# A change to a kernel

A Trainium2 kernel in Tile for eight cores. Each change is traced through the code before it is run; then its result is given, and at the end why.

## The inputs

From the reference program:

~~~python
kernel_name = 'mk_decoder_postln_d1_seqx_r8_1b9ce9'
~~~

The reference program's inputs, by name, type and shape, before any split over the cores:

~~~text
x: bfloat16 [32, 64, 512]
ctx_4096: bfloat16 [32, 64, 512]
mask_BxSxS2_ff1: bfloat16 [32, 64, 64]
L0_attn_Wq: bfloat16 [512, 512]
L0_attn_bq: bfloat16 [512]
L0_attn_Wk: bfloat16 [512, 512]
L0_attn_bk: bfloat16 [512]
L0_attn_Wv: bfloat16 [512, 512]
L0_attn_bv: bfloat16 [512]
L0_attn_Wo: bfloat16 [512, 512]
L0_attn_bo: bfloat16 [512]
L0_xattn_wq: bfloat16 [512, 4096]
L0_xattn_wk: bfloat16 [512, 1024]
L0_xattn_wv: bfloat16 [512, 1024]
L0_xattn_wo: bfloat16 [4096, 512]
L0_ffn_gate_w: bfloat16 [16, 512]
L0_ffn_bias: bfloat16 [16]
L0_ffn_Wg: bfloat16 [16, 256, 512]
L0_ffn_Wu: bfloat16 [16, 256, 512]
L0_ffn_Wd: bfloat16 [16, 512, 256]
L0_ffn_Sg: bfloat16 [256, 512]
L0_ffn_Su: bfloat16 [256, 512]
L0_ffn_Sd: bfloat16 [512, 256]
~~~

## The kernel

This version passes the check below.

~~~python
import math
from contextlib import nullcontext
import numpy as np
import ml_dtypes
import concourse.bass as bass
import concourse.tile as tile
from concourse import mybir
BF = mybir.dt.bfloat16
F32 = mybir.dt.float32
AF = mybir.ActivationFunctionType
ALU = mybir.AluOpType
AX = mybir.AxisListType
ALL = [list(range(8))]
CORES = ("core_a", "core_b", "hbm")
NEG = -1e30
EPS = 1e-5
def input_shard_spec():
    s = (CORES, None, None)
    return {
        "x": s,
        "ctx_4096": s,
        "mask_BxSxS2_ff1": s,
        "L0_ffn_Wg": s,
        "L0_ffn_Wu": s,
        "L0_ffn_Wd": s,
    }
def _tables():
    bf = ml_dtypes.bfloat16
    ident = np.eye(128, dtype=np.float32)
    q = np.arange(128)[:, None] % 64
    k = np.arange(64)[None, :]
    causal = np.where(k <= q, 0.0, NEG).astype(np.float32)
    inv = 1.0 / 10000.0 ** (np.arange(0, 128, 2, dtype=np.float32) / 128)
    ang = inv[:, None].astype(np.float32) * np.arange(64, dtype=np.float32)[None, :]
    cos = np.concatenate([np.cos(ang)] * 2, 0)
    sin = np.concatenate([np.sin(ang)] * 2, 0)
    cb = np.concatenate([ident, causal, cos, -sin, sin], 1).astype(bf)
    par = (np.arange(128) // 16) % 2
    cf = np.concatenate([ident, (par == 0)[:, None], (par == 1)[:, None]], 1).astype(np.float32)
    return cb, cf
def bc(ap, dim, n):
    ap = ap.unsqueeze(dim)
    sh = list(ap.shape)
    sh[dim] = n
    return ap.broadcast_to(sh)
def kernel(tc, ins, outs):
    nc = tc.nc
    ins = {k: v[tuple(slice(None) for _ in v.shape)] for k, v in ins.items()}
    outs = [o[tuple(slice(None) for _ in o.shape)] for o in outs]
    V, S, P, G = nc.vector, nc.scalar, nc.tensor, nc.gpsimd
    cbn, cfn = _tables()
    cb_d = nc.inline_tensor(cbn, "const_bf")
    cf_d = nc.inline_tensor(cfn, "const_f32")
    KB = 1024
    ET = mybir.EngineType
    with (
        tc.sbuf_pool(name="big", bufs=1) as big,
        tc.sbuf_pool(name="cst", bufs=1) as cst,
        tc.sbuf_pool(name="act", bufs=1) as act,
        tc.sbuf_pool(name="wk", bufs=2) as wkp,
        tc.psum_pool(name="ps", bufs=8) as psp,
    ):
        def ps(name="b", dt=F32):
            return psp.tile([128, 512] if dt == F32 else [128, 1024], dt, tag="ps", name=name)
        warm = big.tile([128, 512], BF, offset=96 * KB, name="warm")
        V.memset(warm[:], 1.0)
        wp = ps("warm")
        for _ in range(9):
            P.matmul(wp[:], warm[:, 0:128], warm[:], start=True, stop=True)
        xf = ins["x"].flatten_outer_dims()
        cxf = ins["ctx_4096"].flatten_outer_dims()
        cb = cst.tile([128, 384], BF, name="cb")
        nc.scalar.dma_start(out=cb[:], in_=cb_d[:, :])
        ident = cb[:, 0:128]
        causal = cb[:, 128:192]
        cosT = cb[:, 192:256]
        sinT = cb[:, 256:384].rearrange("p (a k) -> p a k", a=2)
        wT = {}
        for i, nm in enumerate(("q", "k", "v", "o")):
            wT[nm] = big.tile([128, 4, 512], BF, offset=i * 4 * KB, name="wT_" + nm)
        xT = big.tile([128, 4, 256], BF, offset=84 * KB, name="xT")
        cT = big.tile([128, 4, 256], BF, offset=86 * KB, name="cT")
        def tload(dst, src):
            nc.sync.dma_start_transpose(dst, src)
        tload(wT["q"][:], ins["L0_attn_Wq"])
        bqk = cst.tile([128, 128], BF, name="bqk")
        G.memset(bqk[:], 0.0)
        nc.scalar.dma_start(out=bqk[0:4, :], in_=ins["L0_attn_bq"].rearrange("(o p) -> o p", p=128))
        tload(xT[:], xf)
        nc.scalar.dma_start(out=bqk[4:8, :], in_=ins["L0_attn_bk"].rearrange("(o p) -> o p", p=128))
        tload(wT["k"][:], ins["L0_attn_Wk"])
        cf = cst.tile([128, 130], F32, name="cf")
        nc.scalar.dma_start(out=cf[:], in_=cf_d[:, :])
        tload(wT["v"][:], ins["L0_attn_Wv"])
        bvb = cst.tile([128, 512], BF, name="bvb")
        nc.scalar.dma_start(out=bvb[:], in_=ins["L0_attn_bv"].partition_broadcast(128))
        tload(cT[:], cxf)
        wk = big.tile([128, 4, 1024], BF, offset=24 * KB, name="wk")
        nc.sync.dma_start(out=wk[:], in_=ins["L0_xattn_wk"].rearrange("(c p) n -> p c n", p=128))
        tload(wT["o"][:], ins["L0_attn_Wo"])
        wv = big.tile([128, 4, 1024], BF, offset=32 * KB, name="wv")
        nc.sync.dma_start(out=wv[:], in_=ins["L0_xattn_wv"].rearrange("(c p) n -> p c n", p=128))
        mk = act.tile([128, 2, 64], BF, name="mk")
        nc.sync.dma_start(
            out=mk[:], in_=ins["mask_BxSxS2_ff1"].flatten_outer_dims().rearrange("(t p) k -> p t k", p=128)
        )
        xn = big.tile([128, 2, 512], BF, offset=80 * KB, name="xn")
        nc.sync.dma_start(out=xn[:], in_=xf.rearrange("(t p) d -> p t d", p=128))
        bob = cst.tile([128, 512], BF, tag="bob", name="bob")
        nc.sync.dma_start(out=bob[:], in_=ins["L0_attn_bo"].partition_broadcast(128))
        ebb = cst.tile([128, 16], BF, name="ebb")
        nc.sync.dma_start(out=ebb[:], in_=ins["L0_ffn_bias"].partition_broadcast(128))
        wq = []
        wqd = ins["L0_xattn_wq"].rearrange("(c p) n -> p c n", p=128)
        for g, off in enumerate((48, 56, 64, 72)):
            wq.append(big.tile([128, 4, 1024], BF, offset=off * KB, name=f"wq{g}"))
        def load_wq(g):
            nc.sync.dma_start(out=wq[g][:], in_=wqd[:, :, g * 1024:(g + 1) * 1024])
        wod = ins["L0_xattn_wo"].rearrange("(h p) d -> p h d", p=128)
        wos = [big.tile([128, 16, 512], BF, offset=96 * KB, name="wo0"), None]
        def load_wo(i):
            if i:
                wos[1] = big.tile([128, 16, 512], BF, offset=112 * KB, name="wo1")
            nc.sync.dma_start(out=wos[i][:], in_=wod[:, i * 16:(i + 1) * 16, :])
        myT = big.tile([128, 2, 3, 1024], BF, offset=134 * KB, name="myT")
        moe = [None, None]
        shw = big.tile([128, 3, 1024], BF, offset=128 * KB, name="shw")
        def cpv(out, in_):
            nc.any.tensor_copy(out, in_)
        def cps(out, in_):
            nc.any.tensor_copy(out, in_)
        evn = [0]
        def alt(out, in_):
            evn[0] += 1
            (cpv if evn[0] % 2 else cps)(out, in_)
        xres = act.tile([128, 2, 512], F32, name="xres")
        x1 = xres
        x2 = xres
        x1T = act.tile([128, 2, 4, 128], BF, name="x1T")
        x2T = x1T
        mh = cst.tile([128, 1], F32, name="mh")
        bcol = cst.tile([128, 8], F32, name="bcol")
        def ln_stats(src):
            st = wkp.tile([128, 6], F32, tag="st", name="st")
            V.bn_stats(st[:], src)
            mv = wkp.tile([128, 2], F32, tag="mv", name="mv")
            V.bn_aggr(mv[:], st[:])
            ve = wkp.tile([128, 1], F32, tag="ve", name="ve")
            V.tensor_scalar(ve[:], mv[:, 1:2], EPS, None, ALU.add)
            rs = wkp.tile([128, 1], F32, tag="rs", name="rs")
            G.tensor_tensor(rs[:], ve[:], mh[:], ALU.pow)
            return mv, rs
        SA = [dict(), dict()]
        so = lambda t, off: int((112 + 7.5 * t + off) * KB)
        def s_q(t):
            d = SA[t]
            qps = ps("qps")
            P.matmul(qps[:].rearrange("p (o k) -> p o k", o=4), bqk[:], bc(ident[:, 0:4], 2, 128),
                     start=True, stop=False, skip_group_check=True)
            for o in range(4):
                for c in range(4):
                    P.matmul(qps[:, o * 128:(o + 1) * 128], wT["q"][:, c, o * 128:(o + 1) * 128],
                             xT[:, c, t * 128:(t + 1) * 128], start=False, stop=(c == 3), skip_group_check=True)
            d["qT"] = qT = big.tile([128, 4, 128], BF, offset=so(t, 0), name=f"qT{t}")
            S.copy(qT[:], qps[:].rearrange("p (o k) -> p o k", o=4))
        def s_k(t):
            d = SA[t]
            kps = ps("kps")
            P.matmul(kps[:].rearrange("p (o k) -> p o k", o=4), bqk[:], bc(ident[:, 4:8], 2, 128),
                     start=True, stop=False, skip_group_check=True)
            for o in range(4):
                for c in range(4):
                    P.matmul(kps[:, o * 128:(o + 1) * 128], wT["k"][:, c, o * 128:(o + 1) * 128],
                             xT[:, c, t * 128:(t + 1) * 128], start=False, stop=(c == 3), skip_group_check=True)
            d["kEO"] = kEO = big.tile([128, 4, 2, 2, 64], BF, offset=so(t, 2), name=f"kEO{t}")
            for pr in range(2):
                S.activation(kEO[:, :, :, pr, :], kps[:].rearrange("p (o h k) -> p o h k", o=4, h=2), AF.Copy,
                             scale=cf[:, 128 + pr:129 + pr])
        def s_v(t):
            d = SA[t]
            vps = ps("vps")
            for c in range(4):
                P.matmul(vps[:], xT[:, c, t * 128:(t + 1) * 128], wT["v"][:, c, :], start=(c == 0), stop=(c == 3))
            Va = d["Va"] = big.tile([128, 32, 17], BF, offset=so(t, 4), name=f"Va{t}")
            G.memset(Va[:, :, 16:17], 1.0)
            V.tensor_tensor(Va[:, :, 0:16], vps[:].rearrange("p (h d) -> p h d", d=16),
                            bvb[:].rearrange("p (h d) -> p h d", d=16), ALU.add)
        def s_sc(t, mm):
            d = SA[t]
            if mm == 0:
                d["Pm"] = big.tile([128, 4, 8, 64], BF, offset=(40 + 4 * t) * KB, name=f"Pm{t}")
                d["mx"] = wkp.tile([128, 4, 8], F32, tag="mx", name="mx")
            qT, kEO, Pm, mx = d["qT"], d["kEO"], d["Pm"], d["mx"]
            sc = {}
            for m in (2 * mm, 2 * mm + 1):
                sc[m] = ps("sc")
                P.matmul(sc[m][:].rearrange("p (h k) -> p h k", k=64), ident, bc(causal, 1, 8),
                         start=True, stop=False, skip_group_check=True)
            for c in range(4):
                for hb in range(2):
                    for m in sc:
                        P.matmul(sc[m][hb * 64:(hb + 1) * 64, c * 128:(c + 1) * 128],
                                 qT[32 * m:32 * m + 32, c, hb * 64:(hb + 1) * 64],
                                 kEO[32 * m:32 * m + 32, c, hb, :, :].rearrange("p a k -> p (a k)"),
                                 start=False, stop=True, skip_group_check=True)
            for m in sc:
                v = sc[m][:].rearrange("p (h k) -> p h k", k=64)
                V.reduce_max(mx[:, m, :], v, axis=AX.X)
                V.tensor_tensor(Pm[:, m], v, bc(mx[:, m, :], 2, 64), ALU.subtract)
                S.activation(Pm[:, m], Pm[:, m], AF.Exp, scale=0.25)
        def s_tr(t, mm, ev):
            d = SA[t]
            if mm == 0:
                d["PT"] = big.tile([128, 4, 8, 64], BF, offset=(88 + 4 * t) * KB, name=f"PT{t}")
                d["att"] = big.tile([128, 512], BF, offset=so(t, 5.25), name=f"att{t}")
            Pm, PT = d["Pm"], d["PT"]
            pt = ps("pt", BF)
            for i in range(16):
                for hb in range(2):
                    r = slice(hb * 64, hb * 64 + 64)
                    P.transpose(pt[r, i * 64:(i + 1) * 64], Pm[r, mm * 2 + i // 8, i % 8, :], ident[r, hb * 64:hb * 64 + 64])
            ev(PT[:, 2 * mm:2 * mm + 2], pt[:].rearrange("p (m c k) -> p m c k", m=2, c=8))
        def s_pv(t, mm):
            d = SA[t]
            PT, att = d["PT"], d["att"]
            ov = ps("o0")
            for c in range(4):
                for m2 in range(2):
                    for a in range(2):
                        for hb in range(2):
                            r = slice(hb * 64, hb * 64 + 64)
                            m = mm * 2 + m2
                            i = c * 4 + m2 * 2 + a
                            P.matmul(ov[r, i * 17:(i + 1) * 17], PT[r, m, c * 2 + a, :],
                                     d["Va"][r, c * 8 + m * 2 + a, :], start=True, stop=True)
            o = ov[:, 0:272].rearrange("p (c x d) -> p c x d", c=4, x=4)
            rs = wkp.tile([128, 4, 4], F32, tag="rsm", name="rsm")
            V.reciprocal(rs[:], o[:, :, :, 16])
            V.tensor_tensor(att[:].rearrange("p (c n x d) -> p n c x d", c=4, n=2, x=4)[:, mm],
                            o[:, :, :, 0:16], bc(rs[:], 3, 16), ALU.mult)
        def s_at(t):
            d = SA[t]
            aT = d["aT"] = big.tile([128, 4, 128], BF, offset=so(t, 1), name=f"aT{t}")
            pt = ps("pat", BF)
            for c in range(4):
                P.transpose(pt[:, c * 128:(c + 1) * 128], d["att"][:, c * 128:(c + 1) * 128], ident)
            S.copy(aT[:], pt[:, 0:512].rearrange("p (c k) -> p c k", c=4))
        def s_wo(t):
            d = SA[t]
            op = ps("op")
            for c in range(4):
                P.matmul(op[:], d["aT"][:, c, :], wT["o"][:, c, :], start=(c == 0), stop=(c == 3))
            xp = wkp.tile([128, 512], F32, tag="xp", name="xp")
            V.tensor_tensor(xp[:], op[:], xres[:, t, :], ALU.add)
            mv, rs = ln_stats(xp[:])
            d["xb"] = xb = wkp.tile([128, 512], BF, tag="xb", name="xb", bufs=1)
            V.tensor_scalar(xb[:], xp[:], mv[:, 0:1], rs[:], ALU.subtract, ALU.mult)
            V.tensor_scalar(x1[:, t, :], xp[:], mv[:, 0:1], rs[:], ALU.subtract, ALU.mult)
        def s_x1(t):
            pt = ps("pxt", BF)
            for c in range(4):
                P.transpose(pt[:, c * 128:(c + 1) * 128], SA[t]["xb"][:, c * 128:(c + 1) * 128], ident)
            S.copy(x1T[:, t], pt[:, 0:512].rearrange("p (c k) -> p c k", c=4))
        def rope(Aps, Bps, dst):
            ab = wkp.tile([128, 2, 8, 64], BF, tag="ab", name="ab")
            S.copy(ab[:, 0], Aps.rearrange("p (n k) -> p n k", k=64))
            S.copy(ab[:, 1], Bps.rearrange("p (n k) -> p n k", k=64))
            m1 = wkp.tile([128, 2, 8, 64], BF, tag="m1", name="m1", bufs=1)
            m2 = wkp.tile([128, 2, 8, 64], BF, tag="m2", name="m2", bufs=1)
            V.tensor_tensor(m1[:].rearrange("p a n k -> p (a n) k"), ab[:].rearrange("p a n k -> p (a n) k"),
                            bc(cosT, 1, 16), ALU.mult)
            V.tensor_tensor(m2[:], ab[:, ::-1], bc(sinT, 2, 8), ALU.mult)
            V.tensor_tensor(dst, m1[:].rearrange("p a n k -> p a (n k)"), m2[:].rearrange("p a n k -> p a (n k)"), ALU.add)
        kAB = act.tile([128, 2, 2, 4, 128], BF, name="kAB")
        VAs = [big.tile([128, 1024], BF, offset=(150 + 2 * t) * KB, name=f"VA{t}") for t in range(2)]
        mb = act.tile([128, 2, 64], BF, name="mb")
        def c_k(t):
            tok = slice(t * 128, (t + 1) * 128)
            A, B = ps("ka"), ps("kb")
            for half, dst in ((0, A), (1, B)):
                for g in range(4):
                    for c in range(4):
                        for i in range(2):
                            o = g * 256 + i * 128 + half * 64
                            P.matmul(dst[i * 64:(i + 1) * 64, g * 128:(g + 1) * 128], wk[:, c, o:o + 64],
                                     cT[:, c, tok], start=(c == 0), stop=(c == 3))
            rope(A[:], B[:], kAB[:, t].rearrange("p a g k -> p a (g k)"))
        def c_v(t, nh):
            tok = slice(t * 128, (t + 1) * 128)
            vp = ps("vp")
            for c in range(4):
                P.matmul(vp[:], cT[:, c, tok], wv[:, c, nh * 512:(nh + 1) * 512], start=(c == 0), stop=(c == 3))
            S.copy(VAs[t][:, nh * 512:(nh + 1) * 512], vp[:])
        def tl_moe(j, i):
            src = ins["L0_ffn_" + ("Wg", "Wu", "Wd")[i]][j]
            tload(myT[:, j, i].rearrange("p (c r) -> p c r", c=(4, 4, 2)[i]), src)
        def tl_sh(i):
            tload(shw[:, i].rearrange("p (c r) -> p c r", c=(4, 4, 2)[i]), ins["L0_ffn_" + ("Sg", "Su", "Sd")[i]])
        def bcast(j):
            moe[j] = big.tile([128, 8, 3, 1024], BF, offset=48 * j * KB, name=f"moe{j}")
            with tc.collective(replica_groups=ALL, shared_outs=[moe[j][:]], sems=1) as cc:
                src = myT[:, j].rearrange("p a b -> p (a b)")
                dst = moe[j][:].rearrange("p r a b -> p r (a b)")
                cc.remote_dma_broadcast_einops(dst, src, remote_sem=cc.sems[0], repeat="R p f -> S p R f")
                cc.wait_inc(cc.sems[0], 16, acquire=[moe[j][:]])
        gwT = cst.tile([128, 4, 16], F32, name="gwT")
        ebf = cst.tile([128, 16], F32, name="ebf")
        cwbs = [None, None]
        wops = [None, None]
        U = {}
        def x_q(t, g):
            d = U.setdefault((t, g // 2), dict(q=[None, None]))
            A, B = ps("qa"), ps("qb")
            for half, dst in ((0, A), (1, B)):
                for j in range(4):
                    for c in range(4):
                        for i in range(2):
                            o = i * 512 + j * 128 + half * 64
                            P.matmul(dst[i * 64:(i + 1) * 64, j * 128:(j + 1) * 128],
                                     wq[g][:, c, o:o + 64], x1T[:, t, c, :], start=(c == 0), stop=(c == 3))
            q = wkp.tile([128, 2, 4, 128], BF, tag=f"q{g % 2}", name="q")
            rope(A[:], B[:], q[:].rearrange("p a g k -> p a (g k)"))
            d["q"][g % 2] = q
        def x_sc(t, gp):
            d = U[t, gp]
            sc = []
            for rr in range(2):
                s = ps("xsc")
                P.matmul(s[:].rearrange("p (h k) -> p h k", k=64), ident, bc(mb[:, t], 1, 8),
                         start=True, stop=False, skip_group_check=True)
                sc.append(s)
            for g2 in range(2):
                g = gp * 2 + g2
                for j in range(4):
                    for half in range(2):
                        for hb in range(2):
                            for rr in range(2):
                                i = g2 * 4 + j
                                P.matmul(sc[rr][hb * 64:(hb + 1) * 64, i * 64:(i + 1) * 64],
                                         d["q"][g2][rr * 64:(rr + 1) * 64, half, j, hb * 64:(hb + 1) * 64],
                                         kAB[rr * 64:(rr + 1) * 64, t, half, g, hb * 64:(hb + 1) * 64],
                                         start=False, stop=(half == 1), skip_group_check=True)
            d["Pm"] = Pm = wkp.tile([128, 2, 8, 64], BF, tag="xPm", name="xPm")
            mx = wkp.tile([128, 2, 8], BF, tag="xmx", name="xmx")
            sm = wkp.tile([128, 2, 8], F32, tag="xsm", name="xsm")
            rc = wkp.tile([128, 2, 8], F32, tag="xrc", name="xrc")
            for rr in range(2):
                v = sc[rr][:].rearrange("p (h k) -> p h k", k=64)
                V.tensor_reduce(mx[:, rr, :], v, axis=AX.X, op=ALU.max, negate=True)
                P.matmul(v, ident, bc(mx[:, rr, :], 2, 64), start=False, stop=True, skip_group_check=True)
                S.activation(Pm[:, rr], v, AF.Exp, scale=1.0 / math.sqrt(128.0))
            for rr in range(2):
                V.reduce_sum(sm[:, rr, :], Pm[:, rr], axis=AX.X)
                V.reciprocal(rc[:, rr, :], sm[:, rr, :])
                G.tensor_tensor(Pm[:, rr], Pm[:, rr], bc(rc[:, rr, :], 2, 64), ALU.mult)
        def x_tr(t, gp):
            d = U[t, gp]
            d["PT"] = PT = wkp.tile([128, 2, 8, 64], BF, tag="xPT", name="xPT")
            pt = ps("xpt", BF)
            for rr in range(2):
                for i in range(8):
                    for hb in range(2):
                        r = slice(hb * 64, hb * 64 + 64)
                        P.transpose(pt[r, (rr * 8 + i) * 64:(rr * 8 + i + 1) * 64], d["Pm"][r, rr, i, :],
                                    ident[r, hb * 64:hb * 64 + 64])
            for rr in range(2):
                (cpv if rr else cps)(PT[:, rr], pt[:, rr * 512:(rr + 1) * 512].rearrange("p (i k) -> p i k", i=8))
        def x_pv(t, g):
            d = U[t, g // 2]
            PT = d["PT"]
            oT = wkp.tile([128, 2, 4, 2, 64], BF, tag="oT", name="oT")
            ov = [ps("xo0"), ps("xo1")]
            for rr in range(2):
                kv = 2 * g + rr
                for hb in range(2):
                    r = slice(hb * 64, hb * 64 + 64)
                    P.matmul(ov[hb][:, rr * 256:(rr + 1) * 256].rearrange("p (j k) -> p j k", j=4),
                             VAs[t][r, kv * 128:(kv + 1) * 128], PT[r, rr, (g % 2) * 4:(g % 2) * 4 + 4, :],
                             start=True, stop=True)
            for hb in range(2):
                (cpv if hb else cps)(oT[:, :, :, hb, :], ov[hb][:].rearrange("p (r j k) -> p r j k", r=2, j=4))
            d["oT", g % 2] = oT
        def x_wo(t, g):
            d = U[t, g // 2]
            if g == 0:
                wops[t] = psp.tile([128, 512], F32, tag="ps", name="wop")
            for rr in range(2):
                for j in range(4):
                    h = (2 * g + rr) * 4 + j
                    P.matmul(wops[t][:], d["oT", g % 2][:, rr, j].rearrange("p a k -> p (a k)"),
                             wos[h // 16][:, h % 16, :], start=(h == 0), stop=(h == 31))
        R = [dict(), dict()]
        def x_ln(t):
            xp = wkp.tile([128, 512], F32, tag="xp", name="xp2")
            V.tensor_tensor(xp[:], wops[t][:], x1[:, t, :], ALU.add)
            mv, rs = ln_stats(xp[:])
            V.tensor_scalar(x2[:, t, :], xp[:], mv[:, 0:1], rs[:], ALU.subtract, ALU.mult)
        def x_t2(t):
            pt = ps("p2t")
            for c in range(4):
                P.transpose(pt[:, c * 128:(c + 1) * 128], x2[:, t, c * 128:(c + 1) * 128], cf[:, 0:128])
            x2f = R[t]["x2f"] = wkp.tile([128, 4, 128], F32, tag="xp", name="x2f")
            S.copy(x2f[:], pt[:].rearrange("p (c k) -> p c k", c=4))
            V.tensor_copy(x2T[:, t], pt[:].rearrange("p (c k) -> p c k", c=4))
        def r_gate(t):
            lp = ps("lp")
            for c in range(4):
                P.matmul(lp[:, 0:16], R[t]["x2f"][:, c, :], gwT[:, c, :], start=(c == 0), stop=(c == 3))
            th = wkp.tile([128, 16], F32, tag="th", name="th")
            S.activation(th[:], lp[:, 0:16], AF.Tanh, scale=0.5)
            sg = wkp.tile([128, 16], F32, tag="sgm", name="sgm")
            V.tensor_scalar(sg[:], th[:], 0.5, 0.5, ALU.mult, ALU.add)
            V.tensor_tensor(sg[:], sg[:], ebf[:], ALU.add)
            m8 = wkp.tile([128, 8], F32, tag="m8", name="m8")
            V.max(m8[:], sg[:])
            s4 = wkp.tile([128, 1], F32, tag="s4", name="s4")
            V.reduce_sum(s4[:], m8[:, 0:4], axis=AX.X)
            V.tensor_scalar(s4[:], s4[:], 1e-20, None, ALU.add)
            r4 = wkp.tile([128, 1], F32, tag="r4", name="r4")
            V.reciprocal(r4[:], s4[:])
            ind = wkp.tile([128, 16], BF, tag="ind", name="ind")
            V.tensor_scalar(ind[:], sg[:], m8[:, 3:4], None, ALU.is_ge)
            cw = wkp.tile([128, 16], F32, tag="cw", name="cw")
            V.tensor_tensor(cw[:], ind[:], sg[:], ALU.mult)
            P.matmul(lp[0:1, 16:32], one[:], ind[:], start=True, stop=True)
            fl = wkp.tile([1, 16], mybir.dt.int32, tag="fl", name="fl")
            V.tensor_copy(fl[:], lp[0:1, 16:32])
            R[t]["fl"] = fl
            cwh = R[t]["cwh"] = wkp.tile([128, 16], BF, tag="cwh", name="cwh")
            V.tensor_scalar(cwh[:], cw[:], r4[:], 0.5, ALU.mult, ALU.mult)
        def r_regs(t):
            _, R[t]["n"] = nc.values_load_multi_w_load_instructions(R[t]["fl"][0:1, 0:16], engines=[ET.PE])
        def r_cwb(t):
            cwb = cwbs[t] = big.tile([128, 16, 128], BF, offset=(146 + 4 * t) * KB, name=f"cwb{t}")
            for q in range(4):
                cp = ps("cwp")
                for e in range(4):
                    ee = q * 4 + e
                    P.matmul(cp[:, e * 128:(e + 1) * 128], R[t]["cwh"][:, ee:ee + 1].broadcast_to([128, 128]), ident,
                             start=True, stop=True)
                alt(cwb[:, q * 4:(q + 1) * 4, :], cp[:].rearrange("p (e k) -> p e k", e=4))
        accs = [None, None]
        Z = []
        gup = []
        NG = 3
        def when(cond):
            return nullcontext() if cond is None else tc.If(cond > 0)
        def e_gu(t, w, e, n, cond):
            wg = w[:, 0].rearrange("p (c r) -> p c r", c=4)
            wu = w[:, 1].rearrange("p (c r) -> p c r", c=4)
            if len(gup) < NG:
                gup.append(ps(f"gu{len(gup)}"))
            gu = gup[n % NG]
            with when(cond):
                for mat, ww in ((0, wg), (1, wu)):
                    for i in range(2):
                        o = mat * 256 + i * 128
                        for c in range(4):
                            P.matmul(gu[:, o:o + 128], ww[:, c, i * 128:(i + 1) * 128], x2T[:, t, c, :],
                                     start=(c == 0), stop=(c == 3))
            gv = gu[:, 0:256].rearrange("p (i k) -> p i k", i=2)
            uv = gu[:, 256:512].rearrange("p (i k) -> p i k", i=2)
            sg = wkp.tile([128, 2, 128], BF, tag="sg", name="sg", bufs=3)
            S.activation(sg[:], gv, AF.Tanh, scale=0.5)
            V.scalar_tensor_tensor(sg[:], sg[:], 1.0, gv, ALU.add, ALU.mult)
            if e is not None:
                z = wkp.tile([128, 2, 128], BF, tag="z", name="z", bufs=4)
                G.tensor_tensor(sg[:], sg[:], bc(cwbs[t][:, e, :], 1, 2), ALU.mult)
                V.tensor_tensor(z[:], uv, sg[:], ALU.mult)
            else:
                z = wkp.tile([128, 2, 128], BF, tag="zsh", name="zsh", bufs=2)
                V.scalar_tensor_tensor(z[:], sg[:], 0.5, uv, ALU.mult, ALU.mult)
            return z
        def e_dn(t, w, z, parts, cond, start=False, stop=False):
            wd = w[:, 2].rearrange("p (c r) -> p c r", c=2)
            with when(cond):
                for i in parts:
                    P.matmul(accs[t][:], z[:, i, :], wd[:, i, :], start=start, stop=stop, skip_group_check=True)
        of = outs[0].flatten_outer_dims().rearrange("(r t p) d -> t p r d", r=8, t=2)
        FN = [dict(), dict()]
        def f_ln(t):
            xp = FN[t]["xp"] = wkp.tile([128, 512], F32, tag="xp", name="xp3")
            V.tensor_tensor(xp[:], accs[t][:], x2[:, t, :], ALU.add)
            FN[t]["mv"], FN[t]["rs"] = ln_stats(xp[:])
        def f_y(t):
            yb = FN[t]["yb"] = wkp.tile([128, 512], BF, tag="xb", name="yb", bufs=1)
            V.tensor_scalar(yb[:], FN[t]["xp"][:], FN[t]["mv"][:, 0:1], FN[t]["rs"][:], ALU.subtract, ALU.mult)
        def f_send(t):
            every = big.tile([128, 8, 512], BF, offset=(96 + 8 * t) * KB, name=f"every{t}")
            with tc.collective(replica_groups=ALL, shared_outs=[every[:]], sems=1) as cc:
                cc.remote_dma_broadcast_einops(every[:], FN[t]["yb"][:], remote_sem=cc.sems[0], repeat="R p f -> S p R f")
                cc.wait_inc(cc.sems[0], 16, acquire=[every[:]])
            nc.sync.dma_start(out=of[t], in_=every[:])
        G.memset(mh[:], -0.5)
        one = cst.tile([128, 1], BF, name="one")
        G.memset(one[:], 1.0)
        load_wq(0)
        tl_moe(0, 0)
        load_wq(1)
        tl_moe(0, 1)
        tl_moe(0, 2)
        load_wq(2)
        tl_moe(1, 0)
        tl_moe(1, 1)
        load_wq(3)
        tl_moe(1, 2)
        tl_sh(0)
        load_wo(0)
        tl_sh(1)
        tl_sh(2)
        gw = cst.tile([16, 512], BF, tag="bob", name="gw")
        guard = big.tile([128, 2], BF, offset=16 * KB, name="guard")
        for t in range(2):
            G.tensor_tensor(xres[:, t, :], xn[:, t, :], bob[:], ALU.add)
        nc.sync.dma_start(out=gw[:], in_=ins["L0_ffn_gate_w"][:, :])
        G.tensor_tensor(guard[:], shw[:, 2, 0:2], myT[:, 1, 2, 0:2], ALU.add)
        s_q(0)
        s_k(0)
        s_sc(0, 0)
        s_v(0)
        s_sc(0, 1)
        s_q(1)
        s_k(1)
        V.tensor_scalar(mb[:], mk[:], 0.0, NEG, ALU.is_equal, ALU.mult)
        s_tr(0, 0, cps)
        c_k(0)
        s_tr(0, 1, cps)
        s_sc(1, 0)
        s_pv(0, 0)
        s_v(1)
        s_pv(0, 1)
        s_sc(1, 1)
        c_v(0, 0)
        s_at(0)
        c_v(0, 1)
        s_wo(0)
        c_k(1)
        s_tr(1, 0, cps)
        s_x1(0)
        s_tr(1, 1, cps)
        x_q(0, 0)
        s_pv(1, 0)
        s_pv(1, 1)
        x_q(0, 1)
        s_at(1)
        x_sc(0, 0)
        s_wo(1)
        x_q(0, 2)
        load_wo(1)
        x_q(0, 3)
        c_v(1, 0)
        x_tr(0, 0)
        c_v(1, 1)
        x_sc(0, 1)
        x_pv(0, 0)
        s_x1(1)
        x_pv(0, 1)
        bcast(0)
        x_wo(0, 0)
        x_q(1, 0)
        x_wo(0, 1)
        x_tr(0, 1)
        x_q(1, 1)
        x_pv(0, 2)
        x_pv(0, 3)
        x_sc(1, 0)
        x_wo(0, 2)
        x_wo(0, 3)
        x_ln(0)
        x_q(1, 2)
        x_tr(1, 0)
        pg = ps("pg", BF)
        for c in range(4):
            P.transpose(pg[:, c * 16:(c + 1) * 16], gw[:, c * 128:(c + 1) * 128], cb[0:16, 0:16])
        S.copy(gwT[:], pg[:, 0:64].rearrange("p (c e) -> p c e", c=4))
        S.copy(ebf[:], ebb[:])
        x_t2(0)
        x_q(1, 3)
        bcast(1)
        r_gate(0)
        x_pv(1, 0)
        x_sc(1, 1)
        x_pv(1, 1)
        x_wo(1, 0)
        r_cwb(0)
        x_wo(1, 1)
        seq = [(j, r) for j in range(2) for r in range(8)]
        items = []
        for t in range(2):
            items.append((t, None, None))
            items += [(t, j, r) for j, r in seq]
        C0 = 7
        LAG = 2
        zq = {}
        extra = {}
        def at(n, f, *a):
            extra.setdefault(n, []).append((f, a))
        def dn(n):
            t, j, r = items[n]
            if j is None:
                accs[t] = psp.tile([128, 512], F32, tag="ps", name=f"macc{t}")
                e_dn(t, shw, zq[n], [0], None, start=True)
                return
            cond = None if n < C0 else R[t]["n"][2 * r + j]
            e_dn(t, moe[j][:, r], zq.pop(n), [0, 1], cond)
            if n % 17 == 16:
                e_dn(t, shw, zq.pop(17 * t), [1], None, stop=True)
        at(2, x_tr, 1, 1)
        at(3, x_pv, 1, 2)
        at(4, x_pv, 1, 3)
        at(5, x_wo, 1, 2)
        at(5, x_wo, 1, 3)
        at(5, x_ln, 1)
        at(5, r_regs, 0)
        at(8, x_t2, 1)
        at(9, r_gate, 1)
        at(11, r_cwb, 1)
        at(16, r_regs, 1)
        at(19, f_ln, 0)
        at(21, f_y, 0)
        at(23, f_send, 0)
        for n, (t, j, r) in enumerate(items):
            w = shw if j is None else moe[j][:, r]
            e = None if j is None else 2 * r + j
            cond = None if (e is None or n < C0) else R[t]["n"][e]
            zq[n] = e_gu(t, w, e, n, cond)
            if n >= LAG:
                dn(n - LAG)
            for f, a in extra.get(n, []):
                f(*a)
        for n in range(34 - LAG, 34):
            dn(n)
        f_ln(1)
        f_y(1)
        f_send(1)
~~~

## The check

Each version is built for the chip and then run in the instruction-level simulator with its race detector on. The run must end, and the outputs must be finite and agree with the reference within bounds. A version can fail by a data race, a semaphore race, a deadlock, NaN or inf, wrong values, a read of memory that it has not written, or a refusal by the build. The simulator fills memory that was never written with NaN and refuses most reads of bytes that still belong to an earlier tile. Tile gives a tile its slot at its first write; tiles of one tag take their slots in the order in which the code first writes them, while other ready work may be reordered; a deadlock over slots is found when the kernel is built.

## Change 1, to the kernel above

~~~diff
--- before.py
+++ after.py
@@ -442,15 +442,20 @@
         accs = [None, None]
         Z = []
         gup = []
-        NG = 3
+        C0 = 7
+        NG, NB = 5, 9
+        sgs, zs = [], []
         def when(cond):
             return nullcontext() if cond is None else tc.If(cond > 0)
         def e_gu(t, w, e, n, cond):
             wg = w[:, 0].rearrange("p (c r) -> p c r", c=4)
             wu = w[:, 1].rearrange("p (c r) -> p c r", c=4)
-            if len(gup) < NG:
-                gup.append(ps(f"gu{len(gup)}"))
-            gu = gup[n % NG]
+            k = n % 3 if n < NB else (n - NB) % NG
+            if k >= len(gup):
+                gup.append(ps(f"gu{k}"))
+                if cond is not None:
+                    V.memset(gup[k][:], 0.0)
+            gu = gup[k]
             with when(cond):
                 for mat, ww in ((0, wg), (1, wu)):
                     for i in range(2):
@@ -460,16 +465,29 @@
                                      start=(c == 0), stop=(c == 3))
             gv = gu[:, 0:256].rearrange("p (i k) -> p i k", i=2)
             uv = gu[:, 256:512].rearrange("p (i k) -> p i k", i=2)
-            sg = wkp.tile([128, 2, 128], BF, tag="sg", name="sg", bufs=3)
+            if n < C0:
+                sg = wkp.tile([128, 2, 128], BF, tag="sg", name="sg", bufs=3)
+            else:
+                if len(sgs) < 4:
+                    sgs.append(big.tile([128, 2, 128], BF, offset=134 * KB + 512 * len(sgs), name="sgr"))
+                sg = sgs[(n - C0) % 4]
             S.activation(sg[:], gv, AF.Tanh, scale=0.5)
             V.scalar_tensor_tensor(sg[:], sg[:], 1.0, gv, ALU.add, ALU.mult)
             if e is not None:
-                z = wkp.tile([128, 2, 128], BF, tag="z", name="z", bufs=4)
                 G.tensor_tensor(sg[:], sg[:], bc(cwbs[t][:, e, :], 1, 2), ALU.mult)
-                V.tensor_tensor(z[:], uv, sg[:], ALU.mult)
-            else:
+            return sg, uv
+        def e_z(n, e, sg, uv):
+            if e is None:
                 z = wkp.tile([128, 2, 128], BF, tag="zsh", name="zsh", bufs=2)
                 V.scalar_tensor_tensor(z[:], sg[:], 0.5, uv, ALU.mult, ALU.mult)
+                return z
+            if n < C0:
+                z = wkp.tile([128, 2, 128], BF, tag="z", name="z", bufs=4)
+            else:
+                if len(zs) < 6:
+                    zs.append(big.tile([128, 2, 128], BF, offset=138 * KB + 512 * len(zs), name="zr"))
+                z = zs[(n - C0) % 6]
+            V.tensor_tensor(z[:], uv, sg[:], ALU.mult)
             return z
         def e_dn(t, w, z, parts, cond, start=False, stop=False):
             wd = w[:, 2].rearrange("p (c r) -> p c r", c=2)
@@ -589,9 +607,9 @@
         for t in range(2):
             items.append((t, None, None))
             items += [(t, j, r) for j, r in seq]
-        C0 = 7
-        LAG = 2
+        LAG, LZ = 4, 1
         zq = {}
+        sq = {}
         extra = {}
         def at(n, f, *a):
             extra.setdefault(n, []).append((f, a))
@@ -616,18 +634,21 @@
         at(9, r_gate, 1)
         at(11, r_cwb, 1)
         at(16, r_regs, 1)
-        at(19, f_ln, 0)
-        at(21, f_y, 0)
-        at(23, f_send, 0)
+        at(21, f_ln, 0)
+        at(23, f_y, 0)
+        at(25, f_send, 0)
         for n, (t, j, r) in enumerate(items):
             w = shw if j is None else moe[j][:, r]
             e = None if j is None else 2 * r + j
             cond = None if (e is None or n < C0) else R[t]["n"][e]
-            zq[n] = e_gu(t, w, e, n, cond)
+            sq[n] = (n, e) + e_gu(t, w, e, n, cond)
+            if n >= LZ:
+                zq[n - LZ] = e_z(*sq.pop(n - LZ))
             if n >= LAG:
                 dn(n - LAG)
             for f, a in extra.get(n, []):
                 f(*a)
+        zq[33] = e_z(*sq.pop(33))
         for n in range(34 - LAG, 34):
             dn(n)
         f_ln(1)
~~~

### Trace

1. Hunks in order.
 - Constants: `C0 = 7` moves up; `NG` goes 3 to 5; `NB = 9`, `sgs` and `zs` are new.
 - `e_gu`: the gate/up bank index becomes `k`. New banks (tag "ps", 8 slots) get a `V.memset` if born under a condition.
 - `sg`: from n = 7 it is one of four `big` tiles at 134 KB + 512·i. `e_gu` now returns `(sg, uv)`.
 - `e_z` is new: it forms `z`, from n = 7 in one of six `big` tiles at 138 KB + 512·i.
 - Schedule: `LAG` 2 to 4, `LZ` 1, `sq`, `f_ln`/`f_y`/`f_send` of t = 0 moved two trips later, and a tail call `e_z(*sq.pop(33))`.

2. Index run of `k = n % 3 if n < NB else (n - NB) % NG`. Trips 0 to 8 give 0,1,2,0,1,2,0,1,2; trips 9 to 13 give 0,1,2,3,4; trip 14 gives 0; trip 33 gives 24 % 5 = 4. Can `k >= len(gup)` skip an index? The length is 3 after trip 2, trip 12 asks for 3, and trip 13 asks for 4. Each append lands at its own index, and after that the length is 5.

3. Does any engine read a bank never written? At n = 12 and 13 `cond` is a register value (n ≥ 7 and e not None), so the matmuls may be skipped while `S.activation(sg[:], gv, ...)` still reads. `V.memset(gup[k][:], 0.0)` covers all 512 fp32 columns first. Banks 0 to 2 are born at n = 0, 1, 2 with `cond` None, so their matmuls always run and fill columns 0 to 511. A later skipped trip reads finite stale values, and the matching `e_dn` is under the same condition. Nothing unwritten is read.

4. Does the memset disturb accumulation? It is a fp32 Vector write to PSUM, which is legal for that engine. The Trainium skill's PSUM page says such writes neither set nor clear the written-bits. The first matmul of each 128-column group has `start=(c == 0)`, which clears the bank's bits and overwrites. The four groups run one after another, and an earlier group is complete when the next one clears bits. Sums are right.

5. Reuse distance of a bank. `uv` of item n is now read in `e_z` during trip n + 1. Trip 6 uses bank 0, read again at trip 7, overwritten at trip 9. Trip 8 uses bank 2, read at trip 9, overwritten at trip 11. Trip 9 uses bank 0, overwritten at trip 14. Program order always puts the read before the next write, and Tile makes the semaphores from that order. Two consecutive items never share a bank, so `e_gu(n)` before `e_z(n-1)` does not clobber.

6. PSUM slots. Before the loop `wops[1]` is open, until `x_ln(1)` at trip 5. Trip 4: `wops[1]`, three gu banks, `accs[0]` from `dn(0)`, then two `xo` banks make 7. Trips 8, 9 and 11: three gu, one accumulator and short-lived temporaries whose readers follow at once. Trip 13: five gu plus `accs[0]` makes 6. Trip 21: `dn(17)` first writes `accs[1]` before `f_ln(0)` reads `accs[0]`, so five gu and two accumulators make 7 of 8. No slot wait needs a later instruction.

7. Down-projection timing. `dn(n)` runs at trip n + 4 and `zq[n]` is set at trip n + 1. `dn(16)` at trip 20 finishes `accs[0]`, popping `zq[0]` for the last `shw` part; `f_ln(0)` is at 21, after it. Tail: trip 33 sets `zq[32]`, the added line sets `zq[33]`, and the final range runs 30 to 33. `dn(33)` pops `zq[17]`, set at trip 18. All keys exist.

8. Pool tags of the early items. `z` with `bufs=4`: z1 to z4 are written at trips 2 to 5, `dn(1)` is at trip 5, and z5 is written at trip 6. `sg` with `bufs=3` lives one extra trip. `zsh` holds item 0 and item 17 in two slots, with z0 last read at trip 20. No cycle.

9. Fixed rings. `sgs[(n - 7) % 4]`: n = 7 uses 0, read by `e_z` at trip 8, rewritten at n = 11. `zs[(n - 7) % 6]`: z7 is written at trip 8, consumed by `dn(7)` at trip 11, and rewritten by z13 at trip 14. At the end z33 uses 26 % 6 = 2, whose former user z27 was consumed at trip 31. Item 17 takes one `sgs` slot but no `zs` slot. First appends come at consecutive trips, so the lists are long enough.

10. Bytes under the rings. `myT` is 2·3·1024·2 = 12 KB at 134 KB, to 146 KB. The rings cover 134 to 136 KB and 138 to 141 KB, inside it and away from `cwb0` at 146 KB and `shw`, which ends at 134 KB. Who still reads `myT`? `bcast(1)` is its last reader, printed before `r_gate(0)`, and trip 7 comes after. Is the remote send's read of its source waited for? The passing code reuses `yb` under tag "xb", `bufs=1`, after a broadcast from it, so source release must already be handled there. That is a parallel rather than a proof; the lowering of the broadcast is not printed. By Tile's rule, all accessors of `myT` precede its release.

11. Tile names. All four ring tiles are named "sgr" and all six "zr" in a `bufs=1` pool, whereas every other `big` tile has a unique name such as `name=f"wq{g}"`. If the name served as a shared tag with one slot, the second "sgr" at n = 8 would wait for the release of the first, whose accessors include n = 11: a deadlock at the build. Against this, each tile carries its own `offset=`, and four distinct addresses cannot be one slot. How a tag acts on placed tiles is not in the printed lines, so this remains a risk and not a finding.

12. Registers. `r_regs(1)` at trip 16 loads 16 values while `dn(13)` to `dn(16)` still need four of the t = 0 values, against two in the old schedule: 20 live instead of 18. The Trainium skill does not say how many registers the engine has. The growth is two.

13. Operands. `G.tensor_tensor` touches only `sg` and `cwbs`, both SBUF. `V.tensor_tensor(z[:], uv, sg[:], ...)` has one PSUM input. `cwbs[1]` is made at trip 11 and first read at trip 18. `f_send(0)` at trip 25 writes `every0` at 96 KB, over `wo0`, last read at trip 5. `FN[0]["xp"]` has no competitor in its tag between trips 21 and 23.

14. Weighing. The indices, bank counts, reuse distances and initial contents all close. The riskiest new access is the `sgr` write at 134 KB over the broadcast source `myT`. It is closed by `bcast(1)` standing before the loop as the tile's last accessor. The residual doubt is the repeated name in the `bufs=1` pool, which would show as a slot deadlock at build. The forecast is a pass.

Verdict before the run: it passes the check (chance of passing: 73 in 100).

### Result

The version passed the check.

## Why change 1 passed

A near version read memory that it had not written, or went out of bounds:

~~~text
concourse.bass_interp.WorkerFailure: Worker process crashed during simulation: 1 (exit code 1), 2 (exit code 1), 3 (exit code 1), 4 (exit code 1), 6 (exit code 1), 7 (exit code 1), 8 (exit code 1)
Worker 1 raised RuntimeError: Attempt to read data for psum tensor gu3_2616 (id: 101) accessed memory that's potentially conflicting with
- cwp_2592 (line 64, id: 97)
(The other workers' errors are in this exception's `raised`, and on stderr.)
~~~

From that version to this one:

~~~diff
--- before.py
+++ after.py
@@ -454,4 +454,6 @@
             if k >= len(gup):
                 gup.append(ps(f"gu{k}"))
+                if cond is not None:
+                    V.memset(gup[k][:], 0.0)
             gu = gup[k]
             with when(cond):
~~~

The easiest place to break is the birth of banks 3 and 4. `gup.append(ps(f"gu{k}"))` meets k = 3 at trip 12 and k = 4 at trip 13. Both trips are past `C0 = 7`, so the gate and up matmuls stand under `with when(cond)`. `S.activation(sg[:], gv, AF.Tanh, scale=0.5)` and the later `uv` read stand outside it and run even when no token picked the expert. In this version `V.memset(gup[k][:], 0.0)` writes all 512 columns before the `when`, whichever way the condition goes.

The near version lacks exactly those two lines. Its run refuses a read of `gu3` in bytes that conflict with `cwp`, the tile of `r_cwb`. The message does not name the reading instruction or the skipped arm: likely the `Tanh` activation, after the `If` skipped expert 7 (trip 12 is j = 1, r = 3).

The rule, from the checker's statement and the message, is that most reads of bytes still belonging to an earlier tile are refused. Banks 0 to 2 never needed the memset: they are born at trips 0, 1 and 2, where `cond` is None. The PSUM page adds that a Vector write leaves the written-bits alone; the later `start=(c == 0)` matmuls clear the bank's bits and overwrite the zeros.

On a chip. No chip run of this version is shown, and a pass in the simulator leaves that open.

The trace in hindsight. Step 3 decided it: it asked about the skipped matmuls and closed on the memset line, which the near version's run confirms. Step 13 is false in "over `wo0`, last read at trip 5": at trip 5, `x_wo(1, 2)` and `x_wo(1, 3)` have h from 16 to 31, so `wos[h // 16]` is `wos[1]`; `wo0` is last read in `x_wo(1, 1)`, before the loop. Its conclusion stands.

Step 10 guessed that the broadcast source is released correctly, and steps 11 and 12 left the repeated names "sgr" and "zr" and the register count open. The pass settles these three for the build and simulator.

To carry over. When more PSUM banks are first used inside a runtime `If` while their readers stand outside it, check for an unconditional write of every byte read before the first such read, bank by bank at the trip where each is born.
